# A change to a kernel

A Trainium2 kernel in raw Bass. Each change is traced through the code before it is run; then its result is given, and at the end why.

## The inputs

From the reference program:

~~~python
kernel_name = 'mk_gnn_ffn_d1_gnn_r16_3cc95a'
~~~

The reference program's inputs, by name, type and shape:

~~~text
x: float32 [625, 768]
src: int32 [10000]
dst: int32 [10000]
L0_gnn_W1: float32 [768, 768]
L0_gnn_b1: float32 [768]
L0_gnn_W2: float32 [768, 768]
L0_gnn_b2: float32 [768]
L0_ffn_ln1_g: float32 [768]
L0_ffn_ln1_b: float32 [768]
L0_ffn_ln2_g: float32 [768]
L0_ffn_ln2_b: float32 [768]
L0_ffn_Wq: float32 [12, 768, 64]
L0_ffn_Wk: float32 [12, 768, 64]
L0_ffn_Wv: float32 [12, 768, 64]
L0_ffn_Wp: float32 [768, 768]
L0_ffn_bp: float32 [768]
L0_ffn_Wg: float32 [768, 8]
L0_ffn_W1: float32 [8, 768, 3072]
L0_ffn_b1: float32 [8, 3072]
L0_ffn_W2: float32 [8, 3072, 768]
L0_ffn_b2: float32 [8, 768]
~~~

## The kernel

This version passes the check below. Parts that the changes do not touch are left out, as marked.

~~~python
from contextlib import ExitStack
import concourse.bass as bass
from concourse import mybir
F32 = mybir.dt.float32
F32R = mybir.dt.float32r
BF16 = mybir.dt.bfloat16
F16 = mybir.dt.float16
I32 = mybir.dt.int32
U32 = mybir.dt.uint32
ALU = mybir.AluOpType
ACT = mybir.ActivationFunctionType
AX = mybir.AxisListType.X
N, D = 625, 768
NE = 10000
H, HS = 12, 64
E, DF = 8, 3072
EPS = 1e-5
P = 125
C = N // P
HALF = 314
NP = 2 * HALF
DC = D // 128
HB = D // 2
PAIRS = H // 2
# ... lines 25 to 30 left out
CAP = 128
K_OVER = N // CAP
TILES = E + K_OVER
CH = 3 * D
FCH = DF // (CH // DC)
FW = CH // DC
# ... lines 37 to 40 left out
Y_BACK_AT = 10
OVER_N2 = 5
# ... lines 43 to 53 stand in the diff
MEANS_AT = 14
LOW_W = {39: 0, 42: 1, 45: 2, 48: 3, 51: 4, 54: 5, 57: 6, 60: 7}
FIRST_COUNTS_AT = 67
# ... lines 57 to 64 stand in the diff
NORM_BUSY, GATE_BUSY, RANK_BUSY, CHOICE_BUSY = 14, 4, 8, 12
EARLY = 4
def pairs(hi_lo_a, hi_lo_b):
    (ah, al), (bh, bl) = hi_lo_a, hi_lo_b
    return ((ah, bh), (ah, bl), (al, bh))
def build(nc, x, src, dst, gW1, gb1, gW2, gb2, ln1_g, ln1_b, ln2_g, ln2_b,
          Wq, Wk, Wv, Wp, bp, Wg, W1, b1, W2, b2, out):
    ctx = ExitStack()
    with ctx:
        def sb(name, shape, dt, stack=ctx):
            return stack.enter_context(nc.sbuf_tensor(name, shape, dt))
        def sem(name):
            return ctx.enter_context(nc.semaphore(name))
        def region(name, size, *variants):
            made = {}
            for variant in variants:
                with ExitStack() as s:
                    for n, shape, dt in variant:
                        made[n] = sb(n, shape, dt, s)
            sb(name, [128, size], F32)
            return made
        x1_d = nc.dram_tensor("x1_d", (N, D), F32, kind="Internal").ap()
        xf_d = nc.dram_tensor("xf_d", (N, D), F32, kind="Internal").ap()
        hs_d = nc.dram_tensor("hs_d", ((TILES + 1) * CAP, D), F32, kind="Internal").ap()
        ys_d = nc.dram_tensor("ys_d", ((TILES + 1) * CAP, D), F32, kind="Internal").ap()
        ident = sb("ident", [128, 128], F32)
        cmask = sb("cmask", [P, (C - 1) * P + 126], F32)
        before = sb("before", [P, P], BF16)
# ... lines 93 to 97 left out
        lnT = sb("lnT", [128, 4 * DC], F32)
        rows = sb("rows", [4 * DC, 128], F32)
        b1T = sb("b1T", [128, E * DF // 128], F32)
        wg = sb("wg", [128, DC, E], F32)
        wgs = sb("wgs", [128, DC, E], F32)
        gbias = sb("gbias", [P, E], F32)
# ... lines 104 to 130 left out
        raw = [sb(f"raw{i}", [128, CH], F32) for i in range(F_RAWS)]
        whi = [sb(f"whi{i}", [128, CH], F32R) for i in range(F_SLOTS - 1)]
        wlo = [sb(f"wlo{i}", [128, CH], F32R) for i in range(F_SLOTS - 1)]
# ... lines 134 to 139 stand in the diff
        wlo.append(RW["wlo2"])
        RB = 7680
        R0 = region("r0", RB,
                    [("xTh", [128, DC, NP], F32R), ("xTl", [128, DC, NP], F32R)],
                    [("h1h", [P, C, D], F32R), ("h1l", [P, C, D], F32R)],
                    [("xf", [P, C, D], F32), ("n1", [P, C, D], F32)],
                    [("qh", [128, PAIRS, NP], F32R), ("ql", [128, PAIRS, NP], F32R)],
# ... lines 147 to 169 stand in the diff
                    [("vh", [P, C, D], F32R), ("vl", [P, C, D], F32R)],
                    [("n2", [P, C, D], F32), ("h2T", [128, DC, NP], F32)],
                    [("oh7T", [128, C, P], F32R), ("oh8T", [128, C, P], F32R),
# ... lines 173 to 179 stand in the diff
        S, ohs, ohd = R1["S"], R1["ohs"], R1["ohd"]
        xT = (R0["xTh"], R0["xTl"])
        h0p = (R1["h0h"], R1["h0l"])
# ... lines 183 to 189 stand in the diff
        hs, hgf, hg = R0["hs"], R0["hgf"], (R0["hgh"], R0["hgl"])
        cint = [R2[f"cint{g}"] for g in range(len(GROUPS))]
# ... lines 192 to 204 stand in the diff
        b2h, b2l = whi[1][0:E, 0:D], wlo[1][0:E, 0:D]
        ps = ctx.enter_context(nc.psum_tensor("ps", [128, 8, 512], F32))
        def two(b, rows_=128):
            return ps[0:rows_, b:b + 2, 0:HALF]
        def wide(b, rows_):
            return ps[0:rows_, b:b + 2, 0:HB]
        def halves(t):
            return t.rearrange("p (a b) -> p a b", a=2)
        def blocks(b, rows_, n, width=128):
            flat = ps[0:rows_, b:b + 2, :].rearrange("p a b -> p (a b)")
# ... lines 215 to 225 stand in the diff
            c, r = u // 2 % C, u % 2
            return 2 * r if c == 4 else 2 * (c % 2) + r
# ... lines 228 to 235 left out
        def normed_of(u):
            t, r = divmod(u, 2)
# ... lines 238 to 243 stand in the diff
        def heads_home(h, u):
            t, r = divmod(u, 2)
            m, c = divmod(t, C)
            return h[64 * r:64 * r + 64, m, c * P:(c + 1) * P]
        s_edges, s_x, s_rows, s_b1r, s_wg, s_bc = (sem(n) for n in
                                                   ("edges_in", "x_in", "rows_in", "b1_in", "wg_in", "bias_in"))
        s_bp = sem("bp_in")
        s_zero, s_xfst, s_xfld, s_x1ld = (sem(n) for n in ("hs_zeroed", "xf_stored", "xf_back", "x1_back"))
        s_x1st = [sem(f"x1_stored{c}") for c in range(C)]
# ... lines 253 to 258 stand in the diff
        s_cint = sem("counts_read")
        s_ones, s_big, s_bigs, s_bigi = (sem(n) for n in ("ones_made", "big_marked", "big_summed", "big_known"))
# ... lines 261 to 263 left out
        s_p1, s_hev, s_h0h, s_h0l = sem("x_transformed"), sem("h0_read"), sem("h0_hi"), sem("h0_lo")
        s_ag0 = sem("first_aggregated")
        s_misc, s_miscev = sem("vectors_turned"), sem("vectors_read")
        s_agg, s_aggh, s_aggl = sem("aggregated"), sem("agg_hi", ), sem("agg_lo")
        s_tb, s_xw, s_t, s_hh, s_hl = sem("hidden_biased"), sem("transformed"), sem("hidden_scaled"), sem("hidden_hi"), sem("hidden_lo")
        s_x1, s_xf, s_n1, s_xfb = sem("x1_made"), sem("xf_made"), sem("n1_made"), sem("xf_plus_bp")
        s_n1T, s_aff, s_hTh, s_hTl, s_pad = (sem(n) for n in ("n1_turned", "h_scaled", "hT_hi", "hT_lo", "hT_padded"))
        s_pj, s_pjh, s_pjl = sem("projected"), sem("projected_hi"), sem("projected_lo")
        s_sc, s_mx, s_ex, s_rs = (sem(n) for n in ("scores_done", "max_made", "exp_made", "sum_inverted"))
        s_nm = [sem(n) for n in ("long_rows_normed", "short_rows_normed")]
        s_tr5, s_trh5, s_trl5 = sem("last_keys_turned"), sem("last_keys_hi"), sem("last_keys_lo")
        s_tr, s_trh, s_trl, s_pv, s_pvh, s_pvl = (sem(n) for n in (
            "probs_turned", "probs_hi", "probs_lo", "heads_done", "heads_hi", "heads_lo"))
        s_wp, s_x2, s_base, s_n2, s_n2T, s_h2T, s_gate = (sem(n) for n in (
            "attn_projected", "x2_made", "base_made", "n2_made", "n2_turned", "h2T_made", "gates_done"))
        s_wgs, s_gb, s_gbr = sem("gate_weights_scaled"), sem("gate_bias_done"), sem("gate_bias_read")
# ... lines 280 to 284 left out
        s_iotac, s_oh0, s_hs, s_hgT, s_hga, s_hgh, s_hgl = (sem(n) for n in (
# ... lines 286 to 293 left out
        s_yev, s_yst, s_zt, s_fin, s_out = (sem(n) for n in ("y_read", "y_stored", "zeros_made", "out_made", "out_stored"))
        s_fin2, s_out2 = sem("overflow_out_made"), sem("overflow_out_stored")
# ... lines 296 to 301 stand in the diff
        row = lambda a: a.rearrange("(a n) -> a n", a=1)
        rowc = lambda a: a.rearrange("(c p) -> c p", p=128)
        PARTS = ((0, 112), (112, P))
        def wview(t):
            return t[:, :].rearrange("p (c f) -> p c f", c=3)
        class Count:
            def __init__(self, eng, s):
                self.eng, self.s, self.n = eng, s, 0
            def __call__(self, ins):
                self.n += 1
                ins.then_inc(self.s, 1)
# ... lines 313 to 320 stand in the diff
                return USED[earlier[-1] // 2]
            return (s_h0l, C) if n == 2 else (s_agg, DC) if n >= F_SLOTS else None
        def x_part(i):
            return ps[0:128, 5 + i % 3, 0:384].rearrange("p (n w) -> p n w", w=128)[:, :, 0:P]
        def xT_part(t, i):
            c, hf = divmod(i, 2)
            return t[:, 3 * hf:3 * hf + 3, c * P:(c + 1) * P]
        def agg_bank(m):
            return 4 + 2 * m if m < 2 else 2 * (m % 2)
# ... lines 330 to 336 stand in the diff
        @block.sync
        def _(sp):
            sp.dma_start(ei[:, 0, :], edge(src)).then_inc(s_edges, 16)
            sp.dma_start(ei[:, 1, :], edge(dst)).then_inc(s_edges, 16)
# ... lines 341 to 367 stand in the diff
                                     W1v[e, :, :, n * FW:(n + 1) * FW]).then_inc(s_raw[n % RAWS], 16)
                    else:
                        sp.dma_start(wview(r), W2v[e, :, JW * (n - FCH):JW * (n - FCH + 1), :]
                                     ).then_inc(s_raw[n % RAWS], 16)
            weights(0, 0)
            with sp.Fori(1, E) as t:
                weights(t, t)
            sp.wait_ge(s_route, 1)
            n_over = sp.value_load(over[0:1, 0:1], min_val=0, max_val=K_OVER)
            for c in range(C):
                sp.wait_ge(s_fin, c + 1)
                for r0, r1 in PARTS:
                    sp.dma_start(tok(out)[r0:r1, c, :], base[r0:r1, c, :]).then_inc(s_out, 16)
            with sp.If(n_over > 0):
# ... lines 382 to 384 left out
                sp.wait_ge(s_out, 32 * C)
                for c in range(C):
                    sp.wait_ge(s_fin2, c + 1)
                    for r0, r1 in PARTS:
                        sp.dma_start(tok(out)[r0:r1, c, :], base[r0:r1, c, :]).then_inc(s_out2, 16)
                sp.wait_ge(s_out2, 32 * C)
            sp.wait_ge(s_out, 32 * C)
        @block.gpsimd
        def _(g):
            step = Count(g, s_pool)
            gp = nc.gpsimd
            gp.iota(iota16[:, :], pattern=[[1, 626]], base=0, channel_multiplier=0,
                    allow_small_or_imprecise_dtypes=True).then_inc(s_iota, 1)
            step(gp.memset(ident[:, :], 0.0))
            gp.affine_select(out=ident[:, :], in_=ident[:, :], compare_op=ALU.not_equal, fill=1.0,
                             base=0, pattern=[[-1, 128]], channel_multiplier=1).then_inc(s_const, 1)
            gp.memset(onesb[:, :], 1.0).then_inc(s_const, 1)
            step(gp.memset(cmask[:, :], 0.0))
            gp.affine_select(out=cmask[:, (C - 1) * P:], in_=cmask[:, (C - 1) * P:], compare_op=ALU.is_ge, fill=-1e30,
                             base=0, pattern=[[-1, 126]], channel_multiplier=1).then_inc(s_const, 1)
            step(gp.memset(before[:, :], 1.0))
            gp.affine_select(out=before[:, :], in_=before[:, :], compare_op=ALU.is_gt, fill=0.0,
                             base=0, pattern=[[1, P]], channel_multiplier=-1).then_inc(s_const, 1)
            gp.iota(shift8[:, :], pattern=[[-CAP, E]], base=CAP * (E - 1), channel_multiplier=0,
                    allow_small_or_imprecise_dtypes=True).then_inc(s_const, 1)
            step(gp.memset(tri8[:, :, :], float(CAP)))
            gp.affine_select(out=tri8[:, :, :], in_=tri8[:, :, :], compare_op=ALU.is_gt, fill=0.0,
                             base=0, pattern=[[1, E], [-1, E]], channel_multiplier=0).then_inc(s_const, 1)
            gp.iota(iota8[:, :], pattern=[[1, E]], base=0, channel_multiplier=0,
                    allow_small_or_imprecise_dtypes=True).then_inc(s_const, 1)
            gp.iota(capk[:, :], pattern=[[CAP, K_OVER]], base=CAP, channel_multiplier=0,
                    allow_small_or_imprecise_dtypes=True).then_inc(s_const, 1)
            g.wait_ge(s_x, 32)
            for i, a in enumerate((gb1, gb2)):
                g.dma_start(bc[i][:, :], row(a).broadcast_to((128, D))).then_inc(s_bc, 16)
            g.wait_ge(s_bc, 32)
            g.wait_ge(s_xb, C)
            g.dma_start(bc[1][:, :], row(bp).broadcast_to((128, D))).then_inc(s_bp, 16)
            g.wait_ge(s_bp, 16)
            for c in range(C):
                g.wait_ge(s_n1, c + 1)
                gp.tensor_tensor(xf[:, c, :], xf[:, c, :], bc[1][0:P, :], ALU.add).then_inc(s_xfb, 1)
            g.wait_ge(s_xfb, C)
# ... lines 428 to 438 stand in the diff
                g.dma_start(hs_d[t * CAP:(t + 1) * CAP, :], bc[0][0:CAP, :]).then_inc(s_zero, 16)
# ... lines 440 to 446 stand in the diff
                g.dma_start(base[r0:r1, :, :], tok(x1_d)[r0:r1, :, :]).then_inc(s_x1ld, 16)
            g.wait_ge(s_x1ld, 32)
# ... lines 449 to 457 stand in the diff
            for c in range(C):
# ... lines 459 to 496 left out
        def _(a):
            act = nc.scalar
            def hi(out_, in_, s, func=ACT.Copy):
                act.activation(out_, in_, func).then_inc(s, 1)
# ... lines 501 to 505 left out
            def front(n):
                if n >= F_SLOTS:
                    a.wait_ge(*slot_free(n))
                a.wait_ge(s_raw[n % F_RAWS], raw_value(n))
                hi(front_w[F_SLOT[n]][0][:, :], raw[n % F_RAWS][:, :], s_fhi)
# ... lines 511 to 577 left out
            def h_turned(c):
# ... lines 579 to 581 left out
                for m in range(DC):
                    act.activation(aff[c % 2][:, m, :], blocks(2 * (c % 2), 128, DC, P)[:, m, :], ACT.Identity,
                                   scale=lnT[:, m:m + 1], bias=lnT[:, DC + m:DC + m + 1]).then_inc(s_aff, 1)
                a.wait_ge(s_aff, DC * (c + 1))
                hi(hT[0][:, :, c * P:(c + 1) * P], aff[c % 2][:, :, :], s_hTh)
            def v_out(c):
                a.wait_ge(s_pj, c + 1)
                a.wait_ge(s_x1st[c], 32)
                hi(v[0][:, c, :].rearrange("p (a b) -> p a b", a=2), wide(4 + 2 * (c % 2), P), s_pjh)
            for i in range(C + 1):
                if i == 4:
                    front(5)
                if i:
                    a.wait_ge(s_x1, i)
                    for r0, r1 in PARTS:
                        a.dma_start(tok(x1_d)[r0:r1, i - 1, :], xs[r0:r1, i - 1, :]).then_inc(s_x1st[i - 1], 16)
# ... lines 598 to 625 stand in the diff
                hi(whi[n % SLOTS][:, :], raw[n % RAWS][:, :], s_mhi)
            def exponent(u):
                n = score_cols(u)
                a.wait_ge(s_mx, u + 1)
                act.activation(pr[:, u % PRS, 0:n], pr[:, u % PRS, 0:n], ACT.Exp, bias=negmax[:, u % 4, :],
# ... lines 631 to 636 left out
            def turned(u):
                a.wait_ge(s_tr, u + 1)
                if u >= 4:
                    a.wait_ge(s_pv, u // 2 - 1)
                hi(pT_part(pT[0], u), turned_part(u), s_trh)
            def heads_out(t):
                a.wait_ge(s_pv, t + 1)
                for u in (2 * t, 2 * t + 1):
                    hi(heads_home(q[0], u), heads_part(u), s_pvh)
            for i in range(STEPS + 3):
# ... lines 647 to 661 stand in the diff
                a.wait_ge(s_n2T, c + 1)
# ... lines 663 to 673 left out
            act.activation(rt[:, 7, 0:C], rt[:, 6, 0:C], ACT.Exp).then_inc(s_act, 1)
            split_hi(1, 0)
            split_hi(2, 0)
            def tile_part(n_in, part):
                a.wait_ge(s_hgT, n_in)
                for m in part:
                    act.activation(hgf[:, m, :], blocks(6, 128, DC, CAP)[:, m, :], ACT.Identity,
                                   scale=lnT[:, 2 * DC + m:2 * DC + m + 1],
                                   bias=lnT[:, 3 * DC + m:3 * DC + m + 1]).then_inc(s_hga, 1)
# ... lines 683 to 744 left out
        def _(d):
            dve = nc.vector
            step = Count(d, s_vec)
            def lo(out_, in_, hi_, s, relu=False):
                if relu:
                    dve.scalar_tensor_tensor(out_, in_, 0.0, hi_, ALU.max, ALU.subtract).then_inc(s, 1)
                else:
                    dve.tensor_tensor(out_, in_, hi_, ALU.subtract).then_inc(s, 1)
            def front(n):
                d.wait_ge(s_fhi, n + 1)
                w_hi, w_lo = front_w[F_SLOT[n]]
                lo(w_lo[:, :], raw[n % F_RAWS][:, :], w_hi[:, :], s_flo)
# ... lines 757 to 892 left out
            for i in range(C + 1):
                if i < C:
                    d.wait_ge(s_xw, i + 1)
                    dve.scalar_tensor_tensor(xs[:, i, :].rearrange("p (a b) -> p a b", a=2), wide(4 + 2 * (i % 2), P),
                                             dinv[:, i:i + 1], xs[:, i, :].rearrange("p (a b) -> p a b", a=2),
                                             ALU.mult, ALU.add).then_inc(s_x1, 1)
# ... lines 899 to 921 left out
            v_out(0)
# ... lines 923 to 944 stand in the diff
                if u >= PRS:
                    d.wait_ge(s_tr, u - PRS + 1)
                    if (u - PRS) // 2 % C == 4:
                        d.wait_ge(s_tr5, (u - PRS) // 2 // C + 1)
                dve.tensor_tensor_reduce(pr[:, u % PRS, 0:n], score_rows(u)[:, 0:n],
                                         cmask[:, (C - 1 - c) * P:(C - 1 - c) * P + n], -(float(D) ** -0.5), 1e38,
                                         ALU.add, ALU.min, negmax[:, u % 4, :]).then_inc(s_mx, 1)
            def normed(u):
                n = (u // 2 % C + 1) * P
                dve.tensor_scalar(pr[:, u % PRS, 0:n], pr[:, u % PRS, 0:n], rsum[:, u // 2 % 2, u % 2:u % 2 + 1], None,
                                  ALU.mult).then_inc(s_nm[0], 1)
            def turned(u):
                d.wait_ge(s_trh, u + 1)
                lo(pT_part(pT[1], u), turned_part(u), pT_part(pT[0], u), s_trl)
            def heads_out(t):
# ... lines 960 to 976 stand in the diff
                    d.wait_ge(s_ex, 2 * i + 2)
                    dve.reciprocal(rsum[:, i % 2, :], ssum[:, i % 2, :]).then_inc(s_rs, 1)
                    d.wait_ge(s_rs, i + 1)
                    if i % C >= SHORT:
                        normed(2 * i)
                        normed(2 * i + 1)
                if 1 <= i <= STEPS:
# ... lines 984 to 1000 stand in the diff
                                  xfb[:, c, :].rearrange("p (a b) -> p a b", a=2), ALU.add).then_inc(s_x2, 1)
                d.wait_ge(s_x2, c + 1)
                norm(n2[:, c, :], x2[:, c, :]).then_inc(s_n2, 1)
            d.wait_ge(s_gate, 1)
            lg = rt[:, 0, 0:C * E].rearrange("p (c e) -> p c e", e=E)
# ... lines 1006 to 1009 left out
            d.wait_ge(s_gbr, 1)
# ... lines 1011 to 1148 left out
        def _(pe):
            mm = nc.tensor.matmul
            def wpart(n, c):
                return [wview(t)[:, c % 3, :] for t in front_w[F_SLOT[n + c // 3]]]
# ... lines 1153 to 1163 left out
            def keep_busy(n, left, right, bank=7):
                for _ in range(n):
                    mm(ps[0:left.shape[-1], bank, 0:right.shape[-1]], left, right, start=True, stop=True)
# ... lines 1167 to 1280 left out
            pe.wait_ge(*split(4))
# ... lines 1282 to 1289 left out
            for c in range(C):
                if c >= 2:
                    pe.wait_ge(s_x1, c - 1)
                rows_product(ag, 2 * GNN2, c, 4 + 2 * (c % 2), None if c else {DC - 1: (s_aggl, DC)}).then_inc(s_xw, 1)
# ... lines 1294 to 1296 left out
            pe.wait_ge(*split(2 * WV + 1))
            for c in range(C):
                pe.wait_ge(s_hTl, c + 1)
                if c >= 2:
                    pe.wait_ge(s_pjl, c - 1)
                rows_product(hT, 2 * WV, c, 4 + 2 * (c % 2), None if c else {DC // 2: split(2 * WV + 2)}
                             ).then_inc(s_pj, 1)
# ... lines 1304 to 1329 stand in the diff
                elif t >= 2:
                    pe.wait_ge(s_mx, 2 * t - 2)
                for a0, a1 in ((0, min(n, 512)), (512, n)):
                    if a1 <= a0:
                        continue
# ... lines 1335 to 1341 stand in the diff
                            if i == 2 and a1 == n:
# ... lines 1343 to 1360 stand in the diff
                pe.wait_ge(s_trl, 2 * t + 2)
                if c == 4:
                    pe.wait_ge(s_trl5, m + 1)
                if t:
                    pe.wait_ge(s_pvl, 2 * t)
                for b in range(c + 1):
                    vp = [t_[:, b, m * 128:(m + 1) * 128] for t_ in v]
                    pp = [t_[:, t % 2, b, :] for t_ in pT]
                    for i, (l, rr) in enumerate(pairs(vp, pp)):
                        ins = mm(ps[:, 7, 0:2 * P], l, rr, start=b == 0 and i == 0,
# ... lines 1371 to 1400 stand in the diff
                    pe.wait_ge(s_h2T, 2 * c)
                for m in range(DC):
                    ins = nc.tensor.transpose(blocks(0, 128, DC, P)[:, m, :], n2[:, c, m * 128:(m + 1) * 128],
                                              ident[0:P, 0:P])
# ... lines 1405 to 1412 left out
            pe.wait_ge(s_wgs, 1)
            for c in range(C):
                if c >= 2:
                    pe.wait_ge(s_x2, c - 1)
                rows_product(q, 2 * WP, c, 4 + 2 * (c % 2), None if c else {DC - 1: (s_pvl, 2 * STEPS)}).then_inc(s_wp, 1)
# ... lines 1418 to 1564 left out
~~~

## The check

Each version is built for the chip and then run in the instruction-level simulator with its race detector on. The run must end, and the outputs must be finite and agree with the reference within bounds. A version can fail by a data race, a semaphore race, a deadlock, NaN or inf, wrong values, a read of memory that it has not written, or a refusal by the build. The simulator fills memory that was never written with NaN and refuses most reads of bytes that still belong to an earlier tile.

## Change 1, to the kernel above

~~~diff
--- before.py
+++ after.py
@@ -43,11 +43,22 @@
 TILE_STEPS = {FCH + 2: (0, 1), FCH + 3: (2, 3), FCH + 4: (4, 5)}
 SLOTS = 4
 RAWS = 4
-GNN1, GNN2, WV, WQ, WK, WP = range(6)
-FRONT = 12
-PAIR_FRONT = {(0, 1): 8, (0, 3): 9, (1, 1): 10}
+GNN1, GNN2, WV, WP = range(4)
+FRONT = 8
 F_SLOTS, F_RAWS = 3, 2
-F_SLOT = (0, 1, 2, 0, 1, 2, 0, 3, 1, 2, 0, 1)
+F_SLOT = (0, 1, 2, 0, 1, 2, 0, 1)
+UNITS = 2 * PAIRS
+UNIT_PLACES = 6
+UNIT_SLOT = (0, 0, 1, 1, 0, 1)
+UNIT_COL = (0, D, 0, D, 2 * D, 2 * D)
+UNIT_ORDER = (0, 1, 4, 2, 3, 5) + tuple(range(6, UNITS))
+UNIT_AT = {1: 6, 4: 7, 6: 8, 9: 9, 11: 10, 14: 11}
+QK = 3 * DC
+QK_TURNED = {0: (1, 0, 8)}
+QK_SCORED = {4: (0, 0, 6), 1: (1, 8, QK), 2: (2, 0, 10), 3: (3, 0, 13)}
+QK_LATE = {4: (0, 6, QK), 2: (2, 10, QK), 3: (3, 13, QK)}
+QK_READ = {4: 0, 2: 2, 3: 3}
+WP_PARTS = 4
 E_SLOT = 2
 TURN_X = {16: (0, 1), 19: (2, 3), 22: (4, 5), 25: (6, 7)}
 LOW_X = {20: 0, 21: 1, 23: 2, 24: 3, 26: 4, 27: 5, 29: 6, 30: 7, 35: 8, 36: 9}
@@ -57,8 +68,8 @@
 P1_BANK = (6, 0, 2, 6, 4)
 DEG_COLS = ((5, 0, 2 * P), (4, 2 * P, N + 1))
 EARLY_X = 3
-FILL_BUSY = 8
 STEPS = PAIRS * C
+WP_AT = STEPS - 6
 PRS = 5
 SHORT = 2
 DRAIN_BUSY = 3
@@ -134,6 +145,8 @@
         RW = region("rw", 2 * CH,
                     [("h0", [P, C, D], F32)],
                     [("whi2", [128, CH], F32R), ("wlo2", [128, CH], F32R)],
+                    [("k0h", [128, NP], F32R), ("k0l", [128, NP], F32R), ("kgap", [128, 2 * CH - 4 * NP], F32),
+                     ("k1h", [128, NP], F32R), ("k1l", [128, NP], F32R)],
                     [("xfb", [P, C, D], F32)])
         h0, xfb = RW["h0"], RW["xfb"]
         whi.append(RW["whi2"])
@@ -147,23 +160,22 @@
                     [("whi3", [128, CH], F32R), ("wlo3", [128, CH], F32R),
                      ("hs", [128, D], F32), ("hgf", [128, DC, CAP], F32),
                      ("hgh", [128, DC, CAP], F32R), ("hgl", [128, DC, CAP], F32R)])
-        R1 = region("r1", RB + 608,
+        R1 = region("r1", RB,
                     [("S", [P, C, NP], I32), ("ohs", [P, EU, 626], BF16), ("ohd", [P, EU, HALF], BF16)],
                     [("h0h", [P, C, D], F32R), ("h0l", [P, C, D], F32R)],
                     [("agh", [128, DC, NP], F32R), ("agl", [128, DC, NP], F32R)],
-                    [("hTh", [128, DC, NP], F32R), ("hTl", [128, DC, NP], F32R), ("aff0", [128, DC, P], F32)],
-                    [("pr", [P, PRS, NP - 2], F32), ("pTh", [P, 2, C, 2 * P], F32R), ("pTl", [P, 2, C, 2 * P], F32R)],
+                    [("hTh", [128, DC, NP], F32R), ("hTl", [128, DC, NP], F32R)],
                     [("raw2", [128, CH], F32), ("raw3", [128, CH], F32),
                      ("hid", [128, 2, FW], F32), ("bia", [128, 2, JW, CAP], F32), ("ysb", [128, D], F32),
-                     ("rt", [P, 10, 48], F32), ("tp", [P, E, E], F32),
-                     ("iotac", [P, CAP], F32), ("oh0", [P, C, CAP], F32)])
-        R2 = region("r2", RB,
+                     ("tp", [P, E, E], F32), ("oh0", [P, C, CAP], F32)])
+        R2 = region("r2", RB + 608,
                     [("cint0", [P, C, HALF], I32), ("cint1", [P, C, HALF], I32), ("cint2", [P, C, HALF], I32),
                      ("ei", [P, 2, EC], I32), ("ef", [P, 4, EC], F32), ("iota16", [P, 626], F16)],
-                    [("Sh", [P, C, NP], F32R), ("Sl", [P, C, NP], F32R), ("aff1", [128, DC, P], F32)],
-                    [("whif", [128, CH], F32R), ("wlof", [128, CH], F32R)],
-                    [("kh", [128, PAIRS, NP], F32R), ("kl", [128, PAIRS, NP], F32R)],
-                    [("x2", [P, C, D], F32), ("base", [P, C, D], F32)])
+                    [("Sh", [P, C, NP], F32R), ("Sl", [P, C, NP], F32R), ("aff0", [128, DC, P], F32),
+                     ("aff1", [128, DC, P], F32)],
+                    [("pr", [P, PRS, NP - 2], F32), ("pTh", [P, 2, C, 2 * P], F32R), ("pTl", [P, 2, C, 2 * P], F32R)],
+                    [("x2", [P, C, D], F32), ("base", [P, C, D], F32),
+                     ("rt", [P, 10, 48], F32), ("iotac", [P, CAP], F32)])
         R3 = region("r3", RB,
                     [("xs", [P, C, D], F32), ("tmp", [P, 2, D], F32),
                      ("b1r", [96, 2, 128], F32)],
@@ -173,7 +185,7 @@
                      ("r3pad", [128, RB - 2 * C * P - 2 * DF // 128 * CAP], F32),
                      ("hTT", [128, FCH, 2, JW, CAP], F32R)])
         raw += [R1["raw2"], R1["raw3"]]
-        front_w = [(whi[i], wlo[i]) for i in range(F_SLOTS)] + [(R2["whif"], R2["wlof"])]
+        front_w = [(whi[i], wlo[i]) for i in range(F_SLOTS)]
         whi += [R0["whi3"]]
         wlo += [R0["wlo3"]]
         whi, wlo = ([t[(n + E_SLOT) % SLOTS] for n in range(SLOTS)] for t in (whi, wlo))
@@ -183,7 +195,7 @@
         h1p = (R0["h1h"], R0["h1l"])
         ag = (R1["agh"], R1["agl"])
         hT = (R1["hTh"], R1["hTl"])
-        pr, pT = R1["pr"], (R1["pTh"], R1["pTl"])
+        pr, pT = R2["pr"], (R2["pTh"], R2["pTl"])
         hid, bia, ysb = R1["hid"], R1["bia"], R1["ysb"]
         xf, n1 = R0["xf"], R0["n1"]
         q = (R0["qh"], R0["ql"])
@@ -192,13 +204,13 @@
         ei, ef = R2["ei"], R2["ef"]
         iota16 = R2["iota16"]
         Sd = (R2["Sh"], R2["Sl"])
-        k_ = (R2["kh"], R2["kl"])
+        k_ = [(RW["k0h"], RW["k0l"]), (RW["k1h"], RW["k1l"])]
         x2, base = R2["x2"], R2["base"]
         xs, tmp, b1r = R3["xs"], R3["tmp"], R3["b1r"]
-        aff = (R1["aff0"], R2["aff1"])
+        aff = (R2["aff0"], R2["aff1"])
         v = (R3["vh"], R3["vl"])
         n2, h2T = R3["n2"], R3["h2T"]
-        rt, tp, iotac, oh0 = R1["rt"], R1["tp"], R1["iotac"], R1["oh0"]
+        rt, tp, iotac, oh0 = R2["rt"], R1["tp"], R2["iotac"], R1["oh0"]
         oh7T, oh8T, hTT = R3["oh7T"], R3["oh8T"], R3["hTT"]
         def hTT_part(i, n):
             return hTT[:, FCH - 1 - n, i, :, :]
@@ -215,11 +227,11 @@
             return flat[:, 0:n * 128].rearrange("p (n w) -> p n w", w=128)[:, :, 0:width]
         def turned_part(u):
             nb = min(u // 2 % C + 1, 4)
-            return ps[0:P, 4 + u % 2, 0:512].rearrange("p (n w) -> p n w", w=128)[:, 0:nb, 0:P]
+            return ps[0:P, 4 + (u // (2 * C) + u) % 2, 0:512].rearrange("p (n w) -> p n w", w=128)[:, 0:nb, 0:P]
         def pT_part(t, u):
             return t[:, u // 2 % 2, 0:min(u // 2 % C + 1, 4), P * (u % 2):P * (u % 2 + 1)]
-        def last_turned():
-            return ps[0:P, 6, 0:256].rearrange("p (n w) -> p n w", w=128)[:, :, 0:P]
+        def last_turned(m):
+            return ps[0:P, 4 + m % 2, 0:256].rearrange("p (n w) -> p n w", w=128)[:, :, 0:P]
         def pT_last(t, m):
             return t[:, (C * m + 4) % 2, 4, :].rearrange("p (n w) -> p n w", w=P)
         def score_bank(u):
@@ -238,6 +250,21 @@
             m, c = divmod(t, C)
             short = c < SHORT
             return s_nm[short], 2 * (m * SHORT + c if short else m * (C - SHORT) + c - SHORT) + r + 1
+        def qk_part(g):
+            return ps[:, 6 if g >= 4 else g, 0:HALF]
+        def qk_home(g, i):
+            m, r, half = g // 4, g // 2 % 2, g % 2
+            cols = slice(half * HALF, (half + 1) * HALF)
+            return k_[m % 2][i][:, cols] if r else q[i][:, m, cols]
+        def unit(j, tensors):
+            p = j % UNIT_PLACES
+            return [t[:, UNIT_COL[p]:UNIT_COL[p] + D] for t in tensors[UNIT_SLOT[p]]]
+        def raw_unit(j):
+            return raw[j % UNIT_PLACES // 3][:, j % 3 * D:(j % 3 + 1) * D]
+        def unit_count(j):
+            return UNIT_ORDER.index(j) + 1
+        def window_pair(i):
+            return (i + 1) // C + 1
         def heads_part(u):
             t, r = divmod(u, 2)
             return ps[64 * r:64 * r + 64, 7, P * r:P * (r + 1)]
@@ -253,6 +280,8 @@
         s_iota, s_const, s_pool = sem("columns_numbered"), sem("consts_made"), sem("pool_steps")
         s_raw = [sem(f"raw_in{i}") for i in range(RAWS)]
         s_fhi, s_flo = sem("front_hi"), sem("front_lo")
+        s_unit = [sem(f"qk_weight_in{p}") for p in range(UNIT_PLACES)]
+        s_uhi, s_ulo = sem("qk_weight_hi"), sem("qk_weight_lo")
         s_var, s_root = sem("variances_made"), sem("roots_made")
         s_vec, s_act = sem("vector_steps"), sem("scalar_steps")
         s_oh, s_ohused = sem("onehots_made"), sem("onehots_used")
@@ -296,6 +325,7 @@
         tok = lambda a: a.rearrange("(c p) d -> p c d", p=P)
         mat = lambda a: a.rearrange("(c p) f -> p c f", p=128)
         head = lambda a: a.rearrange("h (c p) s -> c p h s", p=128)
+        one_head = lambda a: a.rearrange("h (c p) s -> h p c s", p=128)
         W1v = W1.rearrange("e (c p) f -> e p c f", p=128)
         W2v = W2.rearrange("e (j p) d -> e p j d", p=128)
         edge = lambda a: a.rearrange("(p c) -> p c", p=P)
@@ -313,8 +343,7 @@
                 self.eng.wait_ge(self.s, self.n)
         def split(n):
             return (s_flo, n)
-        USED = {GNN1: (s_p1, C), GNN2: (s_xw, C), WV: (s_pj, C), WQ: (s_pj, C + PAIRS),
-                WK: (s_pj, C + 2 * PAIRS), WP: (s_wp, C)}
+        USED = {GNN1: (s_p1, C), GNN2: (s_xw, C), WV: (s_pj, C), WP: (s_wp, C)}
         def slot_free(n):
             earlier = [m for m in range(n) if F_SLOT[m] == F_SLOT[n]]
             if earlier:
@@ -330,7 +359,7 @@
         def raw_value(n):
             total = 0
             for m in range(n % F_RAWS, n + 1, F_RAWS):
-                total += 48 if m // 2 in (WQ, WK, WV) else 16
+                total += 48 if m // 2 == WV else 16
             return total
         FULL = [raw_value(FRONT - 2), raw_value(FRONT - 1), 0, 0]
         block = ctx.enter_context(nc.Block())
@@ -341,27 +370,41 @@
             for r0, r1 in PARTS:
                 sp.dma_start(xs[r0:r1, :, :], tok(x)[r0:r1, :, :]).then_inc(s_x, 16)
             sp.wait_ge(s_x, 32)
-            mats = (gW1, gW2, Wv, Wq, Wk, Wp)
-            for n in range(FRONT):
+            mats = (gW1, gW2, Wv, Wp)
+            def front(n):
                 m, half = divmod(n, 2)
                 r = raw[n % F_RAWS]
-                if n >= F_RAWS:
-                    sp.wait_ge(*split(n - F_RAWS + 1))
-                if m in (WQ, WK, WV):
+                if m == WV:
                     for c in range(3):
                         sp.dma_start(wview(r)[:, c, :].rearrange("p (h s) -> p h s", h=H),
                                      head(mats[m])[3 * half + c]).then_inc(s_raw[n % F_RAWS], 16)
                 else:
                     sp.dma_start(wview(r), mat(mats[m])[:, 3 * half:3 * half + 3, :]
                                  ).then_inc(s_raw[n % F_RAWS], 16)
+            for n in range(2 * WP):
+                if n >= F_RAWS:
+                    sp.wait_ge(*split(n - F_RAWS + 1))
+                front(n)
+            for j in range(UNITS):
+                m, r = divmod(j, 2)
+                if j >= UNIT_PLACES:
+                    sp.wait_ge(s_ulo, unit_count(j - UNIT_PLACES))
+                else:
+                    sp.wait_ge(*split(2 * WV + 1 + j // 3))
+                for h in range(2):
+                    sp.dma_start(raw_unit(j).rearrange("p (c h s) -> p c h s", c=DC, h=2)[:, :, h, :],
+                                 one_head((Wq, Wk)[r])[2 * m + h]).then_inc(s_unit[j % UNIT_PLACES], 16)
+            for n in (2 * WP, 2 * WP + 1):
+                sp.wait_ge(s_ulo, UNITS - 3 if n == 2 * WP else UNITS)
+                front(n)
             def weights(e, t):
                 for n in range(SCH):
                     if not isinstance(t, int) or n >= RAWS:
                         sp.wait_ge(s_mlo, SCH * t + n + 1 - RAWS)
                     elif n < F_RAWS:
-                        sp.wait_ge(*split(FRONT - F_RAWS + n + 1))
+                        sp.wait_ge(*split(2 * WP + WP_PARTS // 2 * (n + 1)))
                     else:
-                        sp.wait_ge(s_pv, STEPS)
+                        sp.wait_ge(s_pj, C + 4 * PAIRS)
                     r = raw[n % RAWS]
                     if n < FCH:
                         sp.dma_start(r[:, :].rearrange("p (c f) -> p c f", c=DC),
@@ -428,11 +471,7 @@
             for r0, r1 in PARTS:
                 g.dma_start(tok(xf_d)[r0:r1, :, :], xf[r0:r1, :, :]).then_inc(s_xfst, 16)
             g.dma_start(bc[1][0:E, :], b2[:, :]).then_inc(s_b2in, 16)
-            g.wait_ge(s_xfst, 32)
-            g.wait_ge(s_pj, C + 2 * PAIRS)
-            for r0, r1 in PARTS:
-                g.dma_start(xfb[r0:r1, :, :], tok(xf_d)[r0:r1, :, :]).then_inc(s_xfld, 16)
-            g.wait_ge(s_xfld, 32)
+            g.wait_ge(s_pj, C + 4)
             gp.memset(bc[0][:, :], 0.0).then_inc(s_zt, 1)
             g.wait_ge(s_zt, 1)
             for t in range(TILES + 1):
@@ -440,7 +479,14 @@
             for t in range(E, TILES + 1):
                 g.dma_start(ys_d[t * CAP:(t + 1) * CAP, :], bc[0][0:CAP, :]).then_inc(s_zero, 16)
             g.dma_start(ys_d[0:CAP, :], bc[0][0:CAP, :]).then_inc(s_yst, 16)
-            g.wait_ge(s_sc, 2 * STEPS)
+            g.wait_ge(s_xfst, 32)
+            for c0, c1 in ((0, C - 1), (C - 1, C)):
+                g.wait_ge(s_sc, 2 * (STEPS if c0 else STEPS - C))
+                for r0, r1 in PARTS:
+                    g.dma_start(xfb[r0:r1, c0:c1, :], tok(xf_d)[r0:r1, c0:c1, :]).then_inc(s_xfld, 16)
+            g.wait_ge(s_pv, STEPS)
+            gp.iota(iotac[:, :], pattern=[[1, CAP]], base=0, channel_multiplier=0,
+                    allow_small_or_imprecise_dtypes=True).then_inc(s_iotac, 1)
             for c in range(C):
                 g.wait_ge(s_x1st[c], 32)
             for r0, r1 in PARTS:
@@ -449,9 +495,6 @@
             for c in range(C):
                 g.wait_ge(s_x2, c + 1)
                 gp.tensor_tensor(base[:, c, :], base[:, c, :], x2[:, c, :], ALU.add).then_inc(s_base, 1)
-            g.wait_ge(s_pv, STEPS)
-            gp.iota(iotac[:, :], pattern=[[1, CAP]], base=0, channel_multiplier=0,
-                    allow_small_or_imprecise_dtypes=True).then_inc(s_iotac, 1)
             g.wait_ge(s_zero, 16 * (TILES + 2 + K_OVER))
             g.wait_ge(s_slot, 1)
             g.wait_ge(s_n2, C)
@@ -598,28 +641,44 @@
                 root_of(2)
                 if i >= 2:
                     h_turned(i - 2)
+            def unit_hi(j):
+                a.wait_ge(s_unit[j % UNIT_PLACES], 32 * (j // UNIT_PLACES + 1))
+                if j >= UNIT_PLACES:
+                    a.wait_ge(s_pj, C + 2 * (j - UNIT_PLACES) + 2)
+                else:
+                    a.wait_ge(*USED[(GNN2, WV)[UNIT_SLOT[j]]])
+                hi(unit(j, front_w)[0], raw_unit(j), s_uhi)
+            def qk_out(g):
+                a.wait_ge(s_pj, C + g + 1)
+                if not g:
+                    a.wait_ge(s_xfst, 32)
+                hi(qk_home(g, 0), qk_part(g), s_pjh)
             v_out(0)
             h_turned(4)
             v_out(1)
-            front(6)
+            unit_hi(0)
             v_out(2)
-            front(7)
+            unit_hi(1)
             v_out(3)
+            unit_hi(4)
             v_out(4)
-            def pair_out(r, m):
-                a.wait_ge(s_pj, C + r * PAIRS + m + 1)
-                if not r and not m:
-                    a.wait_ge(s_xfst, 32)
-                hi(halves((q, k_)[r][0][:, m, :]), two(2 * (m % 2)), s_pjh)
-            for r in range(2):
-                for m in range(PAIRS):
-                    pair_out(r, m)
-                    if (r, m) in PAIR_FRONT:
-                        front(PAIR_FRONT[r, m])
-            front(11)
+            unit_hi(2)
+            qk_out(0)
+            unit_hi(3)
+            qk_out(1)
+            unit_hi(5)
+            qk_out(2)
+            qk_out(3)
+            def wp_hi(k):
+                n, part = divmod(k, WP_PARTS // 2)
+                if not k:
+                    a.wait_ge(s_pj, C + 4 * PAIRS)
+                a.wait_ge(s_raw[n], raw_value(2 * WP + n))
+                cols = slice(part * CH // 2, (part + 1) * CH // 2)
+                hi(front_w[n][0][:, cols], raw[n][:, cols], s_fhi)
             def split_hi(n, t):
                 if isinstance(t, int) and n < SLOTS:
-                    a.wait_ge(*USED[WK if n == 0 else WP])
+                    a.wait_ge(*USED[WP])
                 else:
                     a.wait_ge(s_used, SCH * t + n + 1 - SLOTS)
                 a.wait_ge(s_raw[n % RAWS], (SCH // RAWS * 16) * t + FULL[n % RAWS] + 16 * (n // RAWS + 1))
@@ -647,15 +706,25 @@
                 if i < STEPS:
                     exponent(2 * i)
                     exponent(2 * i + 1)
+                if i == 0:
+                    qk_out(4)
+                if i % C == 1 and window_pair(i) < PAIRS:
+                    qk_out(4 * window_pair(i) + 1)
                 if 1 <= i <= STEPS:
                     turned(2 * i - 2)
                     turned(2 * i - 1)
                     if i % C == 0:
                         a.wait_ge(s_tr5, i // C)
-                        hi(pT_last(pT[0], i // C - 1), last_turned(), s_trh5)
+                        hi(pT_last(pT[0], i // C - 1), last_turned(i // C - 1), s_trh5)
                 if i < STEPS and i % C < SHORT:
                     normed(2 * i)
                     normed(2 * i + 1)
+                if i in UNIT_AT:
+                    unit_hi(UNIT_AT[i])
+                if 0 <= i - WP_AT < WP_PARTS:
+                    wp_hi(i - WP_AT)
+                if i % C in QK_READ and window_pair(i) < PAIRS:
+                    qk_out(4 * window_pair(i) + QK_READ[i % C])
                 if 2 <= i < STEPS + 2:
                     heads_out(i - 2)
             def h2_turned(c):
@@ -923,22 +992,40 @@
             h_turned(4)
             for i in range(2):
                 dve.memset(hT[i][:, :, N:NP].bitcast(F32), 0.0).then_inc(s_pad, 1)
+            def unit_lo(j):
+                d.wait_ge(s_uhi, unit_count(j))
+                w_hi, w_lo = unit(j, front_w)
+                lo(w_lo, raw_unit(j), w_hi, s_ulo)
+            def qk_out(g):
+                d.wait_ge(s_pjh, C + g + 1)
+                lo(qk_home(g, 1), qk_part(g), qk_home(g, 0), s_pjl)
             v_out(1)
-            front(6)
+            unit_lo(0)
             v_out(2)
-            front(7)
+            unit_lo(1)
             v_out(3)
+            unit_lo(4)
             v_out(4)
-            def pair_out(r, m):
-                d.wait_ge(s_pjh, C + r * PAIRS + m + 1)
-                lo(halves((q, k_)[r][1][:, m, :]), two(2 * (m % 2)), halves((q, k_)[r][0][:, m, :]), s_pjl)
-            for r in range(2):
-                for m in range(PAIRS):
-                    pair_out(r, m)
-                    if (r, m) in PAIR_FRONT:
-                        front(PAIR_FRONT[r, m])
-            front(11)
-            d.wait_ge(s_pj, 2 * PAIRS + C)
+            d.wait_ge(s_wg, 16)
+            d.wait_ge(s_miscev, 2)
+            dve.tensor_tensor(wgs[:, :, :], wg[:, :, :],
+                              lnT[:, 2 * DC:3 * DC].rearrange("p (m o) -> p m o", o=1).broadcast_to((128, DC, E)), ALU.mult
+                              ).then_inc(s_wgs, 1)
+            d.wait_ge(s_gb, 1)
+            dve.tensor_copy(gbias[:, :], ps[0:P, 6, 0:E]).then_inc(s_gbr, 1)
+            unit_lo(2)
+            qk_out(0)
+            unit_lo(3)
+            qk_out(1)
+            unit_lo(5)
+            qk_out(2)
+            qk_out(3)
+            def wp_lo(k):
+                n, part = divmod(k, WP_PARTS // 2)
+                d.wait_ge(s_fhi, 2 * WP + k + 1)
+                w_hi, w_lo = front_w[n]
+                cols = slice(part * CH // 2, (part + 1) * CH // 2)
+                lo(w_lo[:, cols], raw[n][:, cols], w_hi[:, cols], s_flo)
             def maximum(u):
                 n, c = score_cols(u), u // 2 % C
                 d.wait_ge(s_sc, u + 1)
@@ -960,17 +1047,16 @@
                 for u in (2 * t, 2 * t + 1):
                     d.wait_ge(s_pvh, u + 1)
                     lo(heads_home(q[1], u), heads_part(u), heads_home(q[0], u), s_pvl)
-            d.wait_ge(s_wg, 16)
-            d.wait_ge(s_miscev, 2)
-            dve.tensor_tensor(wgs[:, :, :], wg[:, :, :],
-                              lnT[:, 2 * DC:3 * DC].rearrange("p (m o) -> p m o", o=1).broadcast_to((128, DC, E)), ALU.mult
-                              ).then_inc(s_wgs, 1)
             maximum(0)
             maximum(1)
             for i in range(STEPS + 3):
                 if i + 1 < STEPS:
                     maximum(2 * i + 2)
                     maximum(2 * i + 3)
+                if i == 0:
+                    qk_out(4)
+                if i % C == 1 and window_pair(i) < PAIRS:
+                    qk_out(4 * window_pair(i) + 1)
                 if 1 <= i <= STEPS:
                     turned(2 * i - 2)
                 if i < STEPS:
@@ -984,17 +1070,20 @@
                     turned(2 * i - 1)
                     if i % C == 0:
                         d.wait_ge(s_trh5, i // C)
-                        lo(pT_last(pT[1], i // C - 1), last_turned(), pT_last(pT[0], i // C - 1), s_trl5)
+                        lo(pT_last(pT[1], i // C - 1), last_turned(i // C - 1), pT_last(pT[0], i // C - 1), s_trl5)
+                if i in UNIT_AT:
+                    unit_lo(UNIT_AT[i])
+                if 0 <= i - WP_AT < WP_PARTS:
+                    wp_lo(i - WP_AT)
+                if i % C in QK_READ and window_pair(i) < PAIRS:
+                    qk_out(4 * window_pair(i) + QK_READ[i % C])
                 if 2 <= i < STEPS + 2:
                     heads_out(i - 2)
-                if i == 2:
-                    d.wait_ge(s_gb, 1)
-                    dve.tensor_copy(gbias[:, :], ps[0:P, 6, 0:E]).then_inc(s_gbr, 1)
             d.wait_ge(s_pv, STEPS)
             def split_lo(n, t):
                 d.wait_ge(s_mhi, SCH * t + n + 1)
                 lo(wlo[n % SLOTS][:, :], raw[n % RAWS][:, :], whi[n % SLOTS][:, :], s_mlo)
-            d.wait_ge(s_xfld, 32)
+            d.wait_ge(s_xfld, 64)
             for c in range(C):
                 d.wait_ge(s_wp, c + 1)
                 dve.tensor_tensor(x2[:, c, :].rearrange("p (a b) -> p a b", a=2), wide(4 + 2 * (c % 2), P),
@@ -1304,26 +1393,39 @@
                 if c < 2:
                     turn_n1(c + 3)
             pe.wait_ge(s_pad, 2)
-            for r, w in enumerate((WQ, WK)):
-                pe.wait_ge(*split(2 * w + 2))
-                for m in range(PAIRS):
-                    if r or m >= 2:
-                        pe.wait_ge(s_pjl, C + r * PAIRS + m - 1)
-                    for half in range(2):
-                        for c in range(DC):
-                            wp = [t[:, m * 128:(m + 1) * 128] for t in wpart(2 * w, c)]
-                            hp = [t[:, c, half * HALF:(half + 1) * HALF] for t in hT]
-                            for i, (l, rr) in enumerate(pairs(wp, hp)):
-                                ins = mm(ps[:, 2 * (m % 2) + half, 0:HALF], l, rr,
-                                         start=c == 0 and i == 0, stop=c == DC - 1 and i == 2)
+            def qk_products(g, a0, a1):
+                m, r, half = g // 4, g // 2 % 2, g % 2
+                if a0 == 0:
+                    pe.wait_ge(s_ulo, unit_count(g // 2))
+                    if g >= 4:
+                        pe.wait_ge(s_pjl, C + g)
+                w_hi_lo = [t.rearrange("p (c f) -> p c f", c=DC) for t in unit(g // 2, front_w)]
+                for a_ in range(a0, a1):
+                    c, i = divmod(a_, 3)
+                    l, rr = pairs([t[:, c, :] for t in w_hi_lo],
+                                  [t[:, c, half * HALF:(half + 1) * HALF] for t in hT])[i]
+                    ins = mm(qk_part(g), l, rr, start=a_ == 0, stop=a_ == QK - 1)
+                if a1 == QK:
                     ins.then_inc(s_pj, 1)
-            pe.wait_ge(s_pjl, 2 * PAIRS + C - 1)
+            def next_pair(i, part):
+                if i % C in part and window_pair(i) < PAIRS:
+                    g, a0, a1 = part[i % C]
+                    qk_products(4 * window_pair(i) + g, a0, a1)
+            pe.wait_ge(s_wg, 16)
+            pe.wait_ge(s_pjl, 4)
+            for m in range(DC):
+                ins = mm(ps[0:P, 6, 0:E], lnT[:, 3 * DC + m:3 * DC + m + 1].broadcast_to((128, P)), wg[:, m, :],
+                         start=m == 0, stop=m == DC - 1)
+            ins.then_inc(s_gb, 1)
+            for g in range(4):
+                qk_products(g, 0, QK)
+            pe.wait_ge(s_gbr, 1)
             def scores(t):
                 m, c = divmod(t, C)
                 n = score_cols(2 * t)
-                if t == 1:
-                    pe.wait_ge(s_pjl, 2 * PAIRS + C)
-                elif c == 4:
+                if c == 0:
+                    pe.wait_ge(s_pjl, C + 4 * (m + 1))
+                if c == 4:
                     pe.wait_ge(s_mx, 2 * t)
                 elif c == 0 and t:
                     pe.wait_ge(s_mx, 2 * t - 1)
@@ -1335,7 +1437,7 @@
                     for i in range(3):
                         for r in range(2):
                             qp = [t_[64 * r:64 * r + 64, m, c * P:(c + 1) * P] for t_ in q]
-                            kp = [t_[64 * r:64 * r + 64, m, a0:a1] for t_ in k_]
+                            kp = [t_[64 * r:64 * r + 64, a0:a1] for t_ in k_[m % 2]]
                             l, rr = pairs(qp, kp)[i]
                             ins = mm(ps[0:P, score_bank(2 * t + r) + a0 // 512, 0:a1 - a0], l, rr,
                                      start=i == 0, stop=i == 2)
@@ -1343,18 +1445,19 @@
                                 ins.then_inc(s_sc, 1)
             def turn(u):
                 pe.wait_ge(*normed_of(u))
-                if u >= 2:
+                if u >= 2 * C and u % (2 * C) == 0:
+                    pe.wait_ge(s_trl, u)
+                elif u >= 2 * C and u % (2 * C) == 1:
+                    pe.wait_ge(s_trl5, u // (2 * C))
+                elif u >= 2:
                     pe.wait_ge(s_trl, u - 1)
                 for b in range(min(u // 2 % C + 1, 4)):
                     ins = nc.tensor.transpose(turned_part(u)[:, b, :], pr[:, u % PRS, b * P:(b + 1) * P], ident[0:P, 0:P])
                 ins.then_inc(s_tr, 1)
             def turn_last(t):
-                if t >= C:
-                    pe.wait_ge(s_trl5, t // C)
-                else:
-                    pe.wait_ge(s_gbr, 1)
+                pe.wait_ge(s_trl, 2 * t + 1)
                 for u in (2 * t, 2 * t + 1):
-                    ins = nc.tensor.transpose(last_turned()[:, u % 2, :], pr[:, u % PRS, 4 * P:5 * P], ident[0:P, 0:P])
+                    ins = nc.tensor.transpose(last_turned(t // C)[:, u % 2, :], pr[:, u % PRS, 4 * P:5 * P], ident[0:P, 0:P])
                 ins.then_inc(s_tr5, 1)
             def values(t):
                 m, c = divmod(t, C)
@@ -1371,30 +1474,26 @@
                                  stop=b == c and i == 2)
                 ins.then_inc(s_pv, 1)
             scores(0)
+            next_pair(-1, QK_SCORED)
+            next_pair(-1, QK_LATE)
             for i in range(STEPS + 2):
                 if i + 1 < STEPS:
                     scores(i + 1)
-                    if i < 2:
-                        keep_busy(FILL_BUSY, k_[0][:, 0, 0:128], k_[0][:, 0, 0:512])
-                    if i == 1:
-                        pe.wait_ge(s_wg, 16)
-                        pe.wait_ge(s_miscev, 2)
-                        for m in range(DC):
-                            ins = mm(ps[0:P, 6, 0:E], lnT[:, 3 * DC + m:3 * DC + m + 1].broadcast_to((128, P)), wg[:, m, :],
-                                     start=m == 0, stop=m == DC - 1)
-                        ins.then_inc(s_gb, 1)
+                next_pair(i, QK_SCORED)
                 if i >= STEPS:
                     keep_busy(DRAIN_BUSY, v[0][:, 0, 0:128], v[0][:, 0, 0:512], 0)
                 if 1 <= i <= STEPS:
                     turn(2 * i - 2)
                     turn(2 * i - 1)
-                    if i % C == 0:
-                        turn_last(i - 1)
+                next_pair(i, QK_TURNED)
+                if 1 <= i <= STEPS and i % C == 0:
+                    turn_last(i - 1)
+                next_pair(i, QK_LATE)
                 if i >= 2:
                     values(i - 2)
             pe.wait_ge(s_pvl, 2 * (STEPS - C))
             pe.wait_ge(s_trl, 2 * STEPS)
-            pe.wait_ge(*split(FRONT))
+            pe.wait_ge(*split(2 * WP + WP_PARTS))
             def turn_n2(c):
                 pe.wait_ge(s_n2, c + 1)
                 if c:
~~~

### Trace

1. The diff in order.
 - Constants: FRONT 12→8, WQ/WK leave the front ring, UNIT_* and QK_* tables enter.
 - RW gains k0/kgap/k1. R1 loses 608 words, R2 gains 608. whif/wlof go; pr, pT, aff0, rt, iotac move to R2.
 - Transpose banks become 4/5 with a flip per pair; `last_turned` leaves bank 6.
 - New helpers (qk_part, qk_home, unit), new semaphores s_unit, s_uhi, s_ulo.
 - SP: unit DMAs, Wp afterwards, new weight waits.
 - GpSimd: xfb, zeroing, iotac and base are reordered.
 - ACT/DVE: unit splits, qk_out, Wp in four parts.
 - PE: Q/K products cut up among the attention steps, gate bias moved forward.

2. Space, in words.
 - R2: x2+base+rt+iotac = 3840+3840+480+128 = 8288, equal to RB+608. pr+pT = 3130+5000 = 8130. Sh+Sl+aff = 6280+1500 = 7780. The cint variant is 5503.
 - R1: hT 7536. The late variant, with JW = 3, is 4608+768+768+768+64+640 = 7616, under 7680. The S/ohs/ohd variant needs 3140+470·EU, and EU is on a line left out.
 - RW: 1256+2096+1256 = 4608. The k tensors fit exactly if sizes are not padded. The untouched r3pad fit is exact in the same way, with 625-word tensors. The total does not grow.

3. Do unit DMAs overwrite raw data still being split? j=0..2 wait s_flo 5 (raw[0], last n=4); j=3..5 wait s_flo 6 (raw[1], n=5). For j=6,7,8,9,10,11 the s_ulo values are 1,2,4,5,3,6, matching the order 0,1,4,2,3,5 in which both ACT and DVE issue. Each place has its own semaphore, 32 per round, and round two is issued only after round one was consumed. Wp half 6 waits s_ulo 9 (units 6,7,8 in raw[0]), half 7 waits 12. Then weights(0) waits s_flo 8 and 10, the ends of the Wp parts. Each overwrite is held back by the matching count.

4. Do unit splits overwrite weights in use? Slot 0 last held n=3 (GNN2), slot 1 n=4 (WV); unit_hi waits s_xw C or s_pj C accordingly. For j≥6 it waits s_pj C+2(j-6)+2, both groups of the earlier unit. Unit 8 at i=6 needs g=5 finished; that ends at i=1. Unit 11 at i=14 needs g=11, ended by i=8. Consumers: unit 6 is needed at i=9 and split at i=1; unit 10 is needed at i=19 and split at i=11. No wait here points forward.

5. Are all 24 groups issued, and in order? window_pair(-1)=1: g=4 is done whole before the loop. i=0 issues g=5 steps 0–7, i=1 steps 8–17, i=2 all of g=6, i=3 all of g=7. For pair 5: i=19,20,21,22,23. s_pj reaches C+24 at i=23, and wp_hi(0) at i=24 waits for that. The readers run g=4 at i=0, then g+1 at i%C==1 and QK_READ at 4, 2, 3, so counts agree with the order.

6. Can the interleave deadlock? At i=0 PE runs scores(1), then g=5 waits s_pjl C+5. DVE reaches qk_out(4) after maximum(2), maximum(3), which need only scores(1), and ACT reaches it after two exponents. At i=3 PE's g=7 needs g=6's lo, on DVE at i=2, which needs PE's late part at i=2. At i=4 scores(5) waits s_pjl C+8, from DVE at i=3, and DVE's maximum(10) comes only afterwards. At i=5, g=9 precedes turn_last and needs only DVE's work of i=4; turn_last needs s_trl 9, from `turned(8)`, after turn(8). The chain always reaches back.

7. PSUM, bank 6. V used it for c=1 and c=3; the gate bias waits `s_pjl, 4`, so both were read. DVE reads the bias, and `pe.wait_ge(s_gbr, 1)` stands before g=4. Each later group waits s_pjl C+g. A group left open in bank 6 meets no foreign `start=True`: scores use 0–3, transposes 4/5, values 7. The Trainium skill says first_mm clears a bank's bits over the written quadrants, so disjoint banks keep the open sum.

8. PSUM, banks 4/5. u=8 is in 4, u=9 in 5, last_turned(0) in 4 after s_trl 9. turn(10) is in bank 5 and waits s_trl 10; turn(11) is in bank 4 and waits s_trl5 1. For m=1, u=18 is in 5, last_turned(1) in 5 after s_trl 19, turn(20) in 4 after s_trl 20, turn(21) in 5 after s_trl5 2. The flip agrees. Banks 0–3: n1 transposes were read by s_hTl 5 before g=0; scores(0) waits s_pjl C+4, which also covers V in 4, 5 and 7. scores(5) keeps s_mx 9.

9. Overlays in SBUF. k0 overlies slot 2 (WV second half), written only after s_pj C+3. k for pair m overwrites m-2 after products which PE issues after those scores; the skill has PE matmuls complete in program order. xfb chunks 0–3 end at word 3072, before k1 at 3352, and wait s_sc 50 (pair 4 done); chunk 4 waits s_sc 60. DVE waits the full 64.

10. R2 and R1. base and iotac wait s_pv 30, after every pT read; x2 and rt also follow s_pv on DVE. pr and pT overwrite Sd and aff only after s_sc, which follows the hT splits. raw2/raw3 wait s_pj C+24, after hT's last read. Does split_hi(0) destroy xfb? Its printed wait is now later, s_wp C; its call is left out, and xfb already shared that slot.

11. Removed waits. s_miscev is gone before PE's gate bias: lnT is read by ACT in h_turned, and PE waits s_hTl beyond that; the copy itself is on lines left out. qh still waits s_xfst. The zeroing of bc[0] waits s_pj C+4, well after the GNN. The new operands keep legal forms: fp32r matmuls of 128×128 by 314 columns, within a bank, and splits from PSUM on ACT/DVE only.

12. Weighing. Nothing printed leads to a fault. The riskiest new access is the open Q/K sum in bank 6 beside the gate bias, closed by `pe.wait_ge(s_gbr, 1)` and s_pjl C+g. What remains is the unseen EU, the padding of the k tensors and the hidden lnT copy. The forecast is that it passes.

Verdict before the run: it passes the check (chance of passing: 77 in 100).

### Result

The version deadlocked.

~~~text
DeadlockException: Deadlock detected!
simulate(): machine quiescent with 23 timeline(s) still parked — deadlock:
  core 0 I-1027: parked on SemWait { wait: SyncWait { sync_type: semaphore, id: 190, ant_name: Some("last_keys_turned"), wait_mode: sem_ge_imm, wait_value: Some(1), wait_reg: None }, receive_overhead_ns: 8 }
  core 0 I-108: parked on SemWait { wait: SyncWait { sync_type: semaphore, id: 132, ant_name: Some("qk_weight_lo"), wait_mode: sem_ge_imm, wait_value: Some(9), wait_reg: None }, receive_overhead_ns: 0 }
  core 0 I-2694: parked on SemWait { wait: SyncWait { sync_type: semaphore, id: 190, ant_name: Some("last_keys_turned"), wait_mode: sem_ge_imm, wait_value: Some(1), wait_reg: None }, receive_overhead_ns: 7 }
[cut]
~~~

## Trying a fix

Two timelines of the cut message wait for `last_keys_turned` 1, that is `s_tr5`; a third waits for `qk_weight_lo` 9, which needs `unit_lo(8)` at i=6. Only `turn_last(4)`, on PE at i=5, raises `s_tr5` to 1. The change made it wait `pe.wait_ge(s_trl, 2 * t + 1)`, 9, because bank 4 still holds turn(8). The ninth `s_trl` is DVE's `turned(8)` at i=5, but `maximum(13)` precedes it and waits `s_tr5` 1, since (13-5)//2 is 4: a circle. ACT reaches its own `s_tr5` wait behind it. A repair can let DVE read turn(8) first. Bank 6 holds the open sum of g=9, and dropping the wait would overwrite bank 4. So `turned(2 * i - 2)` goes before the maxima at every multiple of C, where the circle recurs.

~~~diff
--- before.py
+++ after.py
@@ -1051,4 +1051,6 @@
             maximum(1)
             for i in range(STEPS + 3):
+                if 1 <= i <= STEPS and i % C == 0:
+                    turned(2 * i - 2)
                 if i + 1 < STEPS:
                     maximum(2 * i + 2)
@@ -1058,5 +1060,5 @@
                 if i % C == 1 and window_pair(i) < PAIRS:
                     qk_out(4 * window_pair(i) + 1)
-                if 1 <= i <= STEPS:
+                if 1 <= i <= STEPS and i % C:
                     turned(2 * i - 2)
                 if i < STEPS:
~~~

At i=5 `turned(8)` needs ACT's high part, which follows exponent(10) and exponent(11); their maxima were made at i=4. PE's turn(8) needs only DVE work of i=4. So `s_trl` reaches 9, `turn_last(4)` runs and `maximum(13)` goes on. Each `turned` is still issued once and in the same order, so counts hold. The later steps were never reached, so a hidden race or a second wait circle remains the risk. Chance of passing: 77 in 100.

The patched version read memory that it had not written, or went out of bounds.

~~~text
RuntimeError: Attempt to read data for sbuf tensor qh (id: 70) accessed memory that's potentially conflicting with
  - k1l (line 86, 
~~~

### A second try, on top of the first

The run no longer deadlocks: the first fault is gone and another that it hid now shows. The message, cut after `line 86`, says that a read of `qh` meets bytes that belong to `k1l`. `qh` starts region R0, `k1l` ends the new variant of RW, and `region` does not check that a variant fits its size. The change chose `kgap` as 2 * CH - 4 * NP = 2096 words, so four tensors of 628 fill 4608 exactly, which trace step 2 made conditional on unpadded sizes. A row of 628 words is 2512 bytes, 78.5 times 32; rounding up, the likely cause, pushes `k1l` into R0. A repair can give up slack in `kgap`, yet must keep `k1h` above word 3072, where xfb chunk 3 ends.

~~~diff
--- before.py
+++ after.py
@@ -146,5 +146,5 @@
                     [("h0", [P, C, D], F32)],
                     [("whi2", [128, CH], F32R), ("wlo2", [128, CH], F32R)],
-                    [("k0h", [128, NP], F32R), ("k0l", [128, NP], F32R), ("kgap", [128, 2 * CH - 4 * NP], F32),
+                    [("k0h", [128, NP], F32R), ("k0l", [128, NP], F32R), ("kgap", [128, 2 * CH - 4 * NP - 64], F32),
                      ("k1h", [128, NP], F32R), ("k1l", [128, NP], F32R)],
                     [("xfb", [P, C, D], F32)])
~~~

With `kgap` at 2032 words, rows rounded to 632 end at word 4560, and rows rounded to 640 at 4592, both inside 4608. `k1h` starts at 3296 or later, above the 3072 words that the early xfb load writes. The other new variants keep room or consist of multiples of 32 bytes. Left is a race in the attention steps or at the reuse of RW by the expert weights, whose lines are left out. Chance of passing: 80 in 100.

The patched version passed the check.

The runs confirm both repairs in turn: without the first hunk the version hangs, and without the second it reads foreign bytes. The patched version was not run on a chip. Both faults are cured. The price is that at these steps both maxima now wait for ACT's high part, though moving `turned` between them would do. The circle does not recur "at every multiple of C": at i = 30, `if i + 1 < STEPS` issues no maximum. The rounding to 32 bytes remains a likely cause. The exact fit of `r3pad`, to which step 2 compares the k tensors, does not speak against it: R3 is the last SBUF region in the printed code, so a variant that ran past its size would meet no neighbour.

## Why change 1 failed

The deciding rule comes from the code: an in-order stream cannot pass a wait whose increment depends on its own later instruction. In the kernel before the change, `turn_last` had bank 6 and for t < C waited only for `s_gbr`, made at i == 2; later ones waited for the previous pair's `s_trl5`. A chip would hang as well: the Trainium skill calls VectorE strict FIFO and lists unsatisfiable semaphore waits as a hang cause.

The second fault has its own rule: a region protects its neighbour only while every variant, with each tensor's size as allocated, fits the size reserved for it. Before the change, the printed RW variants were whole tensors with room to spare or rows of 2304 words.

The trace in hindsight. Step 6 failed. It wrote "turn_last needs s_trl 9, from `turned(8)`, after turn(8). The chain always reaches back" but did not list what DVE issues at i = 5 before turned(8). It assumed the queue was free to reach that instruction, although `maximum` and the loop order are both printed. maximum(12) has 7 // 2 = 3 and escapes; the next one does not.

Step 8 used the same new wait only as protection for bank 4 ("last_turned(0) in 4 after s_trl 9"). That ordering holds, but the price of moving `last_turned` out of bank 6, a PE wait on DVE work of the same trip, was not weighed. Step 12 then named the bank 6 sum as the riskiest access, although no step had followed `s_tr5` to its waiters. Its sentence "Nothing printed leads to a fault" was false as well, since every wait of the circle is printed.

Step 2 put its finger on the second fault with "The k tensors fit exactly if sizes are not padded", and step 12 listed the padding as open. Neither asked what a row of 628 words would become, and the deadlock hid the answer until the first patch. The patched version frees 64 words, of which 48 remain if each row of 628 words is rounded to 632.

To carry over. When a change gives the producer of a tile a new wait on a reader's semaphore, list what the reader's in-order stream issues before that increment, and check each of those waits, buffer-reuse waits included, for dependence on the same producer. Where tensors fill a region exactly, recount the total with rounded sizes.
